# A change to a kernel

A Trainium2 kernel in Tile for eight cores. Each change is traced through the code before it is run; then its result is given, and at the end why.

## The inputs

From the reference program:

~~~python
kernel_name = 'mk_conv_preact_d2_conv_nchw384_r4_f1eb52'
~~~

The reference program's inputs, by name, type and shape, before any split over the cores:

~~~text
x: bfloat16 [32, 96, 56, 56]
L0_conv_weight: bfloat16 [96, 1, 31, 31]
L0_conv_bias_term: bfloat16 [96]
L1_conv_ln1_s: bfloat16 [96]
L1_conv_ln1_b: bfloat16 [96]
L1_conv_wq: bfloat16 [96, 96]
L1_conv_bq: bfloat16 [96]
L1_conv_wk: bfloat16 [96, 96]
L1_conv_bk: bfloat16 [96]
L1_conv_wv: bfloat16 [96, 96]
L1_conv_bv: bfloat16 [96]
L1_conv_wo: bfloat16 [96, 96]
L1_conv_bo: bfloat16 [96]
L1_conv_ln2_s: bfloat16 [96]
L1_conv_ln2_b: bfloat16 [96]
L1_conv_w1: bfloat16 [96, 384]
L1_conv_b1: bfloat16 [384]
L1_conv_w2: bfloat16 [384, 96]
L1_conv_b2: bfloat16 [96]
~~~

## The kernel

This version passes the check below. Parts that the changes do not touch are left out, as marked.

~~~python
import math
from contextlib import ExitStack
from concourse import bass, mybir
from concourse.masks import make_identity
from concourse.replica_groups import get_cc_xor_peer_info
BF = mybir.dt.bfloat16
HF = mybir.dt.float16
F32 = mybir.dt.float32
AF = mybir.ActivationFunctionType
ALU = mybir.AluOpType
AX = mybir.AxisListType
ENG = mybir.EngineType
PSUM = bass.MemoryType.PSUM
ALL = [list(range(8))]
C = 96
HW = 3136
CH = 392
KP = 86
TROWS = 34
TLEN = TROWS * KP
PROWS = 37
def input_shard_spec():
    c = ("core_a", "core_b", "hbm")
    return {"x": (None, c, None, None), "L0_conv_weight": (c, None, None, None), "L0_conv_bias_term": (c,)}
def kernel(tc, ins, outs):
    nc = tc.nc
    x, out = ins["x"], outs[0]
    snd = [nc.dram_tensor(f"snd{h}", [16, 12, HW], HF) for h in range(2)]
    rcv = [nc.dram_tensor(f"rcv{h}", [2, 8, 12, HW], HF) for h in range(2)]
    sms = [nc.dram_tensor(f"sms{h}", [16, 12, 2], F32) for h in range(2)]
    rms = [nc.dram_tensor(f"rms{h}", [2, 8, 12, 2], F32) for h in range(2)]
    gs = [nc.dram_tensor(f"gs{b}", [C, 56, 56], BF) for b in range(4)]
    gr = nc.dram_tensor("gr", [4, 8, C, HW], BF)
    pd = nc.dram_tensor("pd", [12, PROWS, KP], BF)
    with (
        tc.tile_pool(name="cst", bufs=1) as cst,
        tc.tile_pool(name="img", bufs=2) as im,
        tc.tile_pool(name="psS", bufs=1, space=PSUM) as psS,
        tc.tile_pool(name="psM", bufs=2, space=PSUM) as psM,
        tc.tile_pool(name="psO", bufs=2, space=PSUM) as psO,
        tc.collective(replica_groups=ALL, shared_outs=[rcv[0][:], rcv[1][:], rms[0][:], rms[1][:], gr[:]], sems=7) as cc,
    ):
        def mm(shape, dt=F32):
            return psM.tile(shape, dt, name="mm", tag="mm")
        nc.scalar.preload_act_table_set("natural_log_exp_and_others")
        idf = cst.tile([128, 128], F32, name="idf")
        idh = cst.tile([128, 128], HF, name="idh")
        G = {}
        SA = psS.tile([128, 2, 512], F32, name="SA")
        SB = psS.tile([128, 2, 512], F32, name="SB")
        NB = 5
        Vst, Kst, mpd, Qb = [], [], [], []
        for k in range(NB):
            for lst, shape, nm, dt in ((Qb, [128, 408], "Qb", HF), (Kst, [128, 8, 64], "Kst", HF),
                                       (Vst, [128, 4, 12, 32], "Vst", BF), (mpd, [128, 4, 128], "mpd", BF)):
                lst.append(cst.tile(shape, dt, name=f"{nm}{k}"))
        def vit_weights():
            idb = cst.tile([128, 128], BF, name="idb")
            nc.vector.tensor_copy(idb[:], idf[:])
            def load(name, shape, ap=None):
                t_ = cst.tile(shape, BF, name=name)
                nc.gpsimd.dma_start(out=t_[:], in_=ap if ap is not None else ins["L1_conv_" + name][:, :])
                return t_
            def col(name):
                t_ = cst.tile([96, 1], BF, name=name + "_c")
                nc.gpsimd.dma_start(out=t_[:], in_=ins["L1_conv_" + name][:].rearrange("(c o) -> c o", o=1))
                return t_
            wv, wo = (load(n, [96, 96]) for n in ("wv", "wo"))
            wqk = []
            for n in ("q", "k"):
                t_ = cst.tile([97, 96], BF, name="w_" + n)
                nc.gpsimd.dma_start(out=t_[0:96, :], in_=ins["L1_conv_w" + n][:, :])
                nc.gpsimd.dma_start(out=t_[96:97, :], in_=ins["L1_conv_b" + n][:].rearrange("(o c) -> o c", o=1))
                wqk.append(t_)
            w1 = load("w1", [96, 384])
            w2 = load("w2s", [128, 3, 96], ins["L1_conv_w2"][:, :].rearrange("(j p) c -> p j c", p=128))
            b1 = load("b1s", [128, 3], ins["L1_conv_b1"][:].rearrange("(j p) -> p j", p=128))
            s1c, s2c, bvc, boc, b2c, l2b = (col(n) for n in ("ln1_s", "ln2_s", "bv", "bo", "b2", "ln2_b"))
            l1b = cst.tile([97, 1], BF, name="l1b")
            nc.gpsimd.memset(l1b[96:97, :], 1.0)
            nc.gpsimd.dma_start(out=l1b[0:96, :], in_=ins["L1_conv_ln1_b"][:].rearrange("(c o) -> c o", o=1))
            cen = cst.tile([96, 96], F32, name="cen")
            nc.vector.tensor_scalar(out=cen[:], in0=idf[0:96, 0:96], scalar1=-1.0 / 96.0, scalar2=None, op0=ALU.add)
            S96 = math.sqrt(96.0)
            S8 = 1.0 / math.sqrt(8.0)
            def padview(ap):
                return ap.rearrange("p (g z) -> p g z", g=4)[:, :, 0:27].rearrange("p g (i e) -> p g i e", e=9)
            def center(w, s, n, name):
                f = cst.tile([96, n], F32, name=name)
                nc.vector.tensor_scalar(out=f[:], in0=w, scalar1=s[:, 0:1], scalar2=None, op0=ALU.mult)
                p = mm([96, n])
                nc.tensor.matmul(p[:], lhsT=cen[:], rhs=f[:], start=True, stop=True)
                return p
            def padded(w, bias_name, scale, aug, name):
                wp = cst.tile([96, 128], HF, name=name + "p")
                nc.vector.memset(wp[:], 0.0)
                p = center(w[0:96], s1c, 96, name + "f")
                nc.vector.tensor_scalar(out=padview(wp[:])[:, :, :, 0:8], in0=p[:].rearrange("p (g i d) -> p g i d", g=4, i=3),
                                        scalar1=S96 * scale, scalar2=None, op0=ALU.mult)
                wr = cst.tile([97, 128], BF, name=name + "r")
                nc.vector.memset(wr[:], 0.0)
                nc.vector.tensor_copy(padview(wr[:])[:, :, :, 0:8], w[:].rearrange("p (g i d) -> p g i d", g=4, i=3))
                if aug:
                    nc.vector.memset(padview(wr[96:97])[:, :, :, 8:9], 64.0)
                pb = mm([128, 1])
                nc.tensor.matmul(pb[:], lhsT=wr[:], rhs=l1b[:], start=True, stop=True)
                bc = cst.tile([128, 1], F32, name=name + "b")
                nc.vector.tensor_scalar(out=bc[:], in0=pb[:], scalar1=scale, scalar2=None, op0=ALU.mult)
                return wp, bc
            wqp, bq = padded(wqk[0], "bq", S8, False, "q")
            wkp, bk = padded(wqk[1], "bk", 1.0, True, "k")
            wvp = cst.tile([96, 96], HF, name="wvp")
            p = center(wv[:], s1c, 96, "vf")
            nc.vector.tensor_scalar(out=wvp[:], in0=p[:], scalar1=S96, scalar2=None, op0=ALU.mult)
            w1p = cst.tile([96, 384], BF, name="w1p")
            p = center(w1[:], s2c, 384, "w1f")
            nc.vector.tensor_scalar(out=w1p[:], in0=p[:], scalar1=S96, scalar2=None, op0=ALU.mult)
            b1p = cst.tile([128, 3], F32, name="b1p")
# ... lines 119 to 122 left out
            p = mm([96, 1])
            nc.tensor.matmul(p[:], lhsT=wv[:], rhs=l1b[0:96, :], start=True, stop=True)
            vb = cst.tile([96, 1], BF, name="vb")
            nc.vector.tensor_add(vb[:], p[:], bvc[:])
            p = mm([96, 1])
            nc.tensor.matmul(p[:], lhsT=wo[:], rhs=vb[:], start=True, stop=True)
            bop = cst.tile([96, 1], F32, name="bop")
            nc.vector.tensor_add(bop[:], p[:], boc[:])
            b2f = cst.tile([96, 1], F32, name="b2f")
            nc.vector.tensor_copy(b2f[:], b2c[:])
            wop = {}
            for side in range(2):
                for i in range(3):
                    sel = cst.tile([96, 128], BF, name=f"sel{side}{i}")
                    nc.vector.memset(sel[:], 0.0)
                    nc.vector.tensor_copy(sel[:].rearrange("p (g z) -> p g z", g=4)[:, :, 16 * side:16 * side + 8],
                                          idf[0:96, 0:96].rearrange("p (g i d) -> p g i d", g=4, i=3)[:, :, i, :])
                    p = mm([128, 96])
                    nc.tensor.matmul(p[:], lhsT=sel[:], rhs=wo[:], start=True, stop=True)
                    t_ = cst.tile([128, 96], BF, name=f"wop{side}{i}")
                    nc.vector.tensor_copy(t_[:], p[:])
                    wop[side, i] = t_
            s98 = cst.tile([128, 98], BF, name="s98")
            nc.vector.memset(s98[:], 0.0)
            for lo in (0, 64):
                nc.vector.tensor_scalar(out=s98[lo:lo + 49, 49 * lo // 64:49 * lo // 64 + 49], in0=idf[lo:lo + 49, lo:lo + 49],
                                        scalar1=1.0 / 64.0, scalar2=None, op0=ALU.mult)
            msk = cst.tile([128, 3], F32, name="msk")
            for i in range(3):
                nc.vector.tensor_reduce(out=msk[:, i:i + 1], in_=idf[:].rearrange("p (g z) -> p g z", g=4)[:, :, 9 * i:9 * i + 9],
                                        axis=AX.XY, op=ALU.add)
            ones32 = cst.tile([128, 32], BF, name="ones32")
# ... lines 155 to 157 left out
            onec = cst.tile([96, 1], BF, name="onec")
            nc.vector.memset(onec[:], 1.0)
            G.update(locals())
        def exchange(hl):
            inc = cc.remote_dma_broadcast_einops(rcv[hl][:], snd[hl][:], remote_sem=cc.sems[5 + hl],
                                                 rearrange="R (S b) c f -> S b R c f")
            inc += cc.remote_dma_broadcast_einops(rms[hl][:], sms[hl][:], remote_sem=cc.sems[5 + hl],
                                                  rearrange="R (S b) c f -> S b R c f")
            cc.wait_inc(cc.sems[5 + hl], inc, acquire=[rcv[hl][:], rms[hl][:]])
        class Img:
            pass
        IM = {}
        def load_image(bl):
            I = IM[bl] = Img()
            I.bl = bl
            I.t = im.tile([96, HW], HF, name="t", tag="t", bufs=3)
            src = rcv[bl // 2][bl % 2].rearrange("r c f -> (r c) f")
            nc.sync.dma_start(out=I.t[:, 0:53 * 56], in_=src[:, 3 * 56:HW])
            nc.sync.dma_start(out=I.t[:, 53 * 56:HW], in_=src[:, 0:3 * 56])
            I.ms = im.tile([96, 2], F32, name="ms_i", tag="ms_i", bufs=3)
            nc.sync.dma_start(out=I.ms[:], in_=rms[bl // 2][bl % 2].rearrange("r c s -> (r c) s"))
            I.st = {k: im.tile([98, 32, 2], F32, name="lst" + k, tag="lst" + k, bufs=2) for k in "ab"}
            I.r = {}
        def ln_piece(I, k, wr):
            src = I.t if k == "a" else I.t1
            sq = im.tile([96, CH], HF if k == "a" else BF, name="sq", tag="sq" + k)
            nc.vector.tensor_tensor(out=sq[:], in0=src[:, CH * wr:CH * wr + CH], in1=src[:, CH * wr:CH * wr + CH], op=ALU.mult)
            ps = SA[0:98, int(k == "b"), 498:506].rearrange("p (a b) -> p a b", b=2)
            for q in range(4):
                nc.tensor.matmul(ps[:, q, 0:1], lhsT=src[:, CH * wr + 98 * q:CH * wr + 98 * q + 98], rhs=G["onec"][:], start=True, stop=True)
                nc.tensor.matmul(ps[:, q, 1:2], lhsT=sq[:, 98 * q:98 * q + 98], rhs=G["onec"][:], start=True, stop=True)
            nc.vector.tensor_copy(I.st[k][:, 4 * wr:4 * wr + 4, :], ps)
        def ln_fin(I, k):
            s_ = I.st[k]
            a = im.tile([98, 32], F32, name="lna", tag="lna")
            nc.vector.scalar_tensor_tensor(out=a[:], in0=s_[:, :, 0], scalar=-1.0 / 96.0, in1=s_[:, :, 0], op0=ALU.mult, op1=ALU.mult)
            v = im.tile([98, 32], F32, name="lnv", tag="lnv")
            nc.vector.scalar_tensor_tensor(out=v[:], in0=s_[:, :, 1], scalar=96e-6, in1=a[:], op0=ALU.add, op1=ALU.add)
            nc.scalar.activation(a[:], v[:], AF.Ln)
            I.r[k] = im.tile([98, 32], HF, name="lnr", tag="lnr" + k, bufs=2)
            nc.scalar.activation(I.r[k][:], a[:], AF.Exp, scale=-0.5)
        def residual(I):
            mb = im.tile([96, 1], F32, name="mb", tag="mb")
            nc.vector.tensor_add(mb[:], I.ms[:, 0:1], G["b2f"][:])
            I.X = AT[0].tile([96, 56, 56], BF, name="X", tag="X", bufs=2)
            tv = I.t[:].rearrange("p (h w) -> p h w", w=56)
            for a, b, n in ((0, 3, 53), (53, 0, 3)):
                nc.gpsimd.tensor_scalar(out=I.X[:, :, b:b + n], in0=tv[:, :, a:a + n], scalar1=I.ms[:, 1:2], scalar2=mb[:],
                                        op0=ALU.mult, op1=ALU.add)
        def bcast(r, wr):
            p = mm([96, CH])
            for k in range(4):
                nc.tensor.matmul(p[:, 98 * k:98 * k + 98], lhsT=r[:, 4 * wr + k:4 * wr + k + 1].to_broadcast([98, 96]),
                                 rhs=idh[0:98, 0:98], start=True, stop=True)
            return p
        def nat(ap):
            return ap.rearrange("p (r w c) -> p r w c", r=7, w=8)
        def win(ap):
            return ap.rearrange("p (w r c) -> p r w c", r=7, w=8)
        cnt = [0]
        class Chunk:
            def __init__(self, I, wr):
                self.I, self.wr = I, wr
                k_ = cnt[0] % NB
                cnt[0] += 1
                self.V, self.K, self.M, self.Q = Vst[k_], Kst[k_], mpd[k_], Qb[k_]
                self.tt = I.t[:, CH * wr:CH * wr + CH]
                self.P, self.O = {}, {}
            def norm(self):
                p = bcast(self.I.r["a"], self.wr)
                self.hn = im.tile([96, CH], HF, name="hn", tag="hn", bufs=5)
                nc.vector.tensor_tensor(out=win(self.hn[:]), in0=nat(self.tt), in1=nat(p[:]), op=ALU.mult)
            def qk(self):
                p = SA[:, :, 298:494]
                for hf in range(2):
                    nc.tensor.matmul(p[:, hf], lhsT=G["wkp"][:], rhs=self.hn[:, 196 * hf:196 * hf + 196], start=True, stop=True)
                nc.scalar.activation(self.K[:].rearrange("p (h w) k -> p h w k", h=2)[:, :, :, 0:49],
                                     p.rearrange("p h (w k) -> p h w k", k=49), AF.Identity, bias=G["bk"][:], scale=1.0)
                p = mm([128, CH])
                nc.tensor.matmul(p[:], lhsT=G["wqp"][:], rhs=self.hn[:], start=True, stop=True)
                nc.scalar.activation(self.Q[:, 0:CH], p[:], AF.Identity, bias=G["bq"][:], scale=1.0)
                self.KM = im.tile([128, 8, 3, 49], HF, name="KM", tag="KM", bufs=4)
                for i in range(3):
                    nc.gpsimd.tensor_scalar(out=self.KM[:, :, i, :], in0=self.K[:, :, 0:49], scalar1=G["msk"][:, i:i + 1], scalar2=None, op0=ALU.mult)
            def v(self):
                p = mm([128, 4, 96])
                for w in range(8):
                    s0 = 64 * (w % 2)
                    nc.tensor.matmul(p[s0:s0 + 49, w // 2, :], lhsT=self.hn[:, 49 * w:49 * w + 49], rhs=G["wvp"][:], start=True, stop=True)
                for side in range(2):
                    nc.scalar.copy(self.V[64 * side:64 * side + 49, :, :, 16 * side:16 * side + 8],
                                   p[64 * side:64 * side + 49].rearrange("p a (h d) -> p a h d", d=8))
            def scores(self, s, dp, hf, stat, mov):
                for pp in range(2):
                    for side in range(2):
                        w = 4 * dp + 2 * pp + side
                        for gg in range(2):
                            g = 2 * hf + gg
                            nc.tensor.matmul(s[64 * side:64 * side + 64, gg, 147 * pp:147 * pp + 147],
                                             lhsT=stat(g, w), rhs=mov[32 * g:32 * g + 32, w].rearrange("p i k -> p (i k)"),
                                             start=True, stop=True)
                return s
            def s1(self, j):
                dp, hf = divmod(j, 2)
                s = self.scores(SA, dp, hf, lambda g, w: self.Q[32 * g:32 * g + 32, 49 * w:49 * w + 64], self.KM)
                o_ = self.M[:, 2 * dp:2 * dp + 2, :].rearrange("p a (g z) -> p g a z", g=4)[:, 2 * hf:2 * hf + 2, :, 0:27]
                nc.vector.tensor_reduce(out=o_.rearrange("p g a (i e) -> p g a i e", e=9)[:, :, :, :, 8],
                                        in_=s[:, :, 0:294].rearrange("p g (a i k) -> p g a i k", a=2, i=3),
                                        axis=AX.X, op=ALU.max, negate=True)
            def qa(self):
                p = mm([128, CH])
                nc.tensor.matmul(p[:], lhsT=G["wqp"][:], rhs=self.hn[:], start=True, stop=False)
                for a in range(4):
                    nc.tensor.matmul(p[:, 98 * a:98 * a + 98], lhsT=self.M[:, a, :], rhs=G["s98"][:], start=False, stop=(a == 3))
                Qa = im.tile([128, 8, 49], HF, name="Qa", tag="Qa")
                nc.scalar.activation(Qa[:].rearrange("p w k -> p (w k)"), p[:], AF.Identity, bias=G["bq"][:], scale=1.0)
                self.QM = im.tile([128, 8, 3, 49], HF, name="QM", tag="QM", bufs=3)
                for i in range(3):
                    nc.vector.tensor_scalar(out=self.QM[:, :, i, :], in0=Qa[:], scalar1=G["msk"][:, i:i + 1], scalar2=None, op0=ALU.mult)
            def s2(self, j):
                dp, hf = divmod(j, 2)
                s = self.scores(SB, dp, hf, lambda g, w: self.K[32 * g:32 * g + 32, w, :], self.QM)
                self.P[j] = P = AT[0].tile([128, 2, 294], BF, name="P", tag="P", bufs=5)
                nc.scalar.activation(P[:], s[:, :, 0:294], AF.Exp)
            def pv(self, j):
                dp, hf = divmod(j, 2)
                if hf == 0:
                    self.O[dp] = psO.tile([128, 294], F32, name="O", tag="o")
                O, P = self.O[dp], self.P[j]
                for pp in range(2):
                    for i in range(3):
                        o0 = 147 * pp + 49 * i
                        for gg in range(2):
                            g = 2 * hf + gg
                            nc.tensor.matmul(O[32 * g:32 * g + 32, o0:o0 + 49], lhsT=self.V[:, 2 * dp + pp, 3 * g + i, :],
                                             rhs=P[:, gg, o0:o0 + 49], start=True, stop=True)
            def on(self, dp):
                D = SB[:, :, 298:445]
                for h in range(2):
                    for g in range(4):
                        nc.tensor.matmul(D[32 * g:32 * g + 32, h], lhsT=G["ones32"][:], rhs=self.P[2 * dp + g // 2][:, g % 2, 147 * h:147 * h + 147],
                                         start=True, stop=True)
                R = AT[0].tile([128, 294], F32, name="R", tag="R")
                nc.scalar.activation(R[:].rearrange("p (h n) -> p h n", h=2), D, AF.Ln)
                nc.scalar.activation(R[:], R[:], AF.Exp, scale=-1.0)
                if dp == 0:
                    self.On = AT[0].tile([128, 4, 3, 49], BF, name="On", tag="On")
                nc.vector.tensor_tensor(out=self.On[:, 2 * dp:2 * dp + 2].rearrange("p a i k -> p (a i k)"), in0=self.O[dp][:], in1=R[:], op=ALU.mult)
            def wo(self):
                if self.wr == 0:
                    self.I.t1 = AT[0].tile([96, HW], BF, name="t1", tag="t1", bufs=2)
                p = mm([96, CH])
                nc.tensor.matmul(p[:], lhsT=idh[0:96, 0:96], rhs=self.tt, start=True, stop=False)
                pv = p[:].rearrange("p (r a s c) -> p s a r c", r=7, s=2, c=7)
                for side in range(2):
                    for i in range(3):
                        nc.tensor.matmul(pv[:, side], lhsT=G["wop"][side, i][:], rhs=self.On[:, :, i, :].rearrange("p a (r c) -> p a r c", c=7),
                                         start=False, stop=(side == 1 and i == 2))
                nc.scalar.activation(self.I.t1[:, CH * self.wr:CH * self.wr + CH], p[:], AF.Identity, bias=G["bop"][:], scale=1.0)
        N = 32
        L = {}
        hook = [None]
        AT = [None]
        def prehook(m):
            if m < -2:
                for wr in range(4 * m + 16, 4 * m + 20):
                    ln_piece(IM[1], "a", wr)
            if m == -3:
                ln_fin(IM[1], "a")
        hook[0] = prehook
        def do(k, f, *a):
            if 0 <= k < N:
                if k not in L:
                    L[k] = Chunk(IM[k // 8], k % 8)
                getattr(L[k], f)(*a)
        def step(m):
            hook[0](m)
            do(m + 2, "s1", 0)
            do(m, "s2", 0)
            do(m - 1, "pv", 3)
            do(m - 1, "on", 1)
            do(m + 1, "qa")
            do(m + 4, "norm")
            do(m + 2, "s1", 1)
            do(m, "s2", 1)
            do(m, "pv", 0)
            do(m + 4, "qk")
            do(m + 2, "s1", 2)
            do(m, "s2", 2)
            do(m, "pv", 1)
            do(m, "on", 0)
            do(m - 1, "wo")
            do(m + 2, "s1", 3)
            do(m, "s2", 3)
            do(m, "pv", 2)
            do(m + 4, "v")
            if 0 <= m - 2 < N:
                ln_piece(IM[(m - 2) // 8], "b", (m - 2) % 8)
        es = ExitStack()
        cb = es.enter_context(tc.tile_pool(name="cb", bufs=1))
        with tc.tile_pool(name="cv", bufs=1) as cv:
            XN, XH = [], []
            wz = cv.tile([112, PROWS, KP], BF, name="tw", tag="tw", bufs=2)
# ... lines 361 to 364 left out
            for hl in range(2):
                XN.append(cv.tile([128, 6, 784], BF, name=f"XN{hl}"))
                XH.append(cb.tile([128, 6, 784], HF, name=f"XH{hl}"))
            def load_x(hl, eng):
                for k in range(8):
                    ch, q = divmod(k, 4)
                    eng[k % len(eng)].dma_start(out=XN[hl][16 * k:16 * k + 16],
                                                in_=xf[16 * hl:16 * hl + 16, 6 * ch:6 * ch + 6, q * 784:(q + 1) * 784])
            load_x(0, [nc.scalar, nc.gpsimd])
            bcv = cv.tile([112, 12], F32, name="bcv")
            bcb = cv.tile([112, 12], BF, name="bcb")
            nc.gpsimd.dma_start(out=bcb[:], in_=bass.AP(ins["L0_conv_bias_term"], 0, [[0, 112], [1, 12]]))
            TW = cv.tile([112, 12, TROWS, 56], BF, name="TW")
            RUN = (TROWS - 1) * KP + 56
            def load_tw(c):
                tw = cv.tile([112, PROWS, KP], BF, name="tw", tag="tw", bufs=2)
                for a in range(2):
                    src = bass.AP(pd, c * PROWS * KP + a * KP + 15, [[1, 56], [1, RUN]])
                    nc.sync.dma_start(out=tw[56 * a:56 * a + 56].rearrange("p r k -> p (r k)")[:, 0:RUN], in_=src)
                nc.scalar.copy(TW[:, c], tw[:, 0:TROWS, 0:56])
            make_identity(nc, idf[:])
            nc.vector.tensor_copy(idh[:], idf[:])
            rev = cv.tile([112, 112], HF, name="rev")
# ... lines 388 to 390 left out
            red = cv.tile([128, 2, 16], F32, name="red")
            nc.vector.tensor_reduce(out=red[:], in_=idf[:].rearrange("p (c q b) -> p c b q", c=2, q=4), axis=AX.X, op=ALU.add)
            Bq = cb.tile([128, 2, 4, 16], F32, name="Bq")
# ... lines 394 to 396 left out
            def gn_stats(st, tag):
                mv = cb.tile([128, 2, 2], F32, name="mv" + tag)
                for g in range(2):
                    nc.vector.bn_aggr(out=mv[:, g, :], in_=st[:, g].rearrange("p a b -> p (a b)"))
                m2 = cb.tile([128, 2, 1], F32, name="m2" + tag)
# ... lines 402 to 406 left out
                ag = cb.tile([128, 2, 2], F32, name="ag" + tag)
                nc.vector.tensor_copy(ag[:], ps[:])
                nc.vector.tensor_mul(m2[:], ag[:, :, 0:1], ag[:, :, 0:1])
                v1 = cb.tile([128, 2, 1], F32, name="v1" + tag)
                nc.vector.scalar_tensor_tensor(out=v1[:], in0=ag[:, :, 1:2], scalar=1e-5, in1=m2[:], op0=ALU.add, op1=ALU.subtract)
                lv = cb.tile([128, 2, 1], F32, name="lv" + tag)
                nc.scalar.activation(lv[:], v1[:], AF.Ln)
                r1 = cb.tile([128, 2, 1], F32, name="r1" + tag)
                nc.scalar.activation(r1[:], lv[:], AF.Exp, scale=-0.5)
                return ag, lv, r1
            def gn1(hl):
                st = cv.tile([128, 2, 6, 6], F32, name=f"sta{hl}")
                for g in range(2):
                    fl = XN[hl][:, 3 * g:3 * g + 3, :].rearrange("p c f -> p (c f)")
                    for k in range(6):
                        nc.vector.bn_stats(out=st[:, g, k, :], in_=fl[:, k * CH:(k + 1) * CH])
                ag, _, r1 = gn_stats(st, f"a{hl}")
                for g in range(2):
                    nc.vector.tensor_scalar(out=XH[hl][:, 3 * g:3 * g + 3, :], in0=XN[hl][:, 3 * g:3 * g + 3, :],
                                            scalar1=ag[:, g, 0:1], scalar2=r1[:, g, :], op0=ALU.subtract, op1=ALU.mult)
            XT, YT, ST2 = {}, {}, {}
            x1 = {}
            def c_in(hl, cp):
# ... lines 430 to 432 left out
                for ch in range(2):
                    xt = cv.tile([112, 28, 16], HF, name="xt", tag="xt", bufs=4)
                    o_ = xt[:].rearrange("p (q j) b -> p q j b", q=4)
                    i_ = pt[:, :, 64 * ch:64 * ch + 64].rearrange("p j (q b) -> p q j b", q=4)
                    if ch:
                        nc.vector.tensor_copy(o_, i_)
                    else:
                        nc.scalar.copy(o_, i_)
                    XT[hl, cp, ch] = xt
            def c_mm(hl, cp, ch):
                c = 6 * ch + cp
                xt = XT.pop((hl, cp, ch))
                po = psO.tile([112, 28, 16], F32, name="po", tag="o")
                order = [0] + [s * k for k in range(1, 9) for s in (1, -1)]
                for n, d in enumerate(order):
                    lo, hi = max(0, -d), min(28, 28 - d)
                    nc.tensor.matmul(po[:, lo:hi, :], lhsT=TW[:, c, 2 * d + 16:2 * d + 18, :].rearrange("p r k -> p (r k)"),
                                     rhs=xt[:, lo + d:hi + d, :], start=(n == 0), stop=(n == 16))
                yt = cv.tile([112, 7, 4, 16], HF, name="yt", tag="yt", bufs=4)
                nc.scalar.activation(yt[:].rearrange("p j q b -> p q j b"), po[:].rearrange("p (q j) b -> p q j b", q=4),
                                     AF.Identity, bias=bcv[:, c:c + 1], scale=1.0 / 16.0)
                YT[hl, cp, ch] = yt
            def c_out(hl, cp):
                pz = mm([128, 7, 112], HF)
                for ch in range(2):
                    yt = YT.pop((hl, cp, ch))
                    for j in range(7):
                        nc.tensor.transpose(pz[64 * ch:64 * ch + 64, j, :], yt[:, j].rearrange("p q b -> p (q b)"), rev[:])
                if cp == 0:
                    x1[hl] = cb.tile([128, 6, 784], F32, name="x1", tag="x1")
                    ST2[hl] = cb.tile([128, 2, 6, 6], F32, name=f"stb{hl}")
                nc.vector.scalar_tensor_tensor(out=x1[hl][:, cp, :], in0=pz[:].rearrange("p j f -> p (j f)"),
                                               scalar=16.0, in1=XN[hl][:, cp, :], op0=ALU.mult, op1=ALU.add)
                for k in range(2):
                    nc.vector.bn_stats(out=ST2[hl][:, cp // 3, 2 * (cp % 3) + k, :], in_=x1[hl][:, cp, CH * k:CH * k + CH])
            def c_fin(hl):
                ag, lv, r1 = gn_stats(ST2[hl], f"b{hl}")
                ms = cb.tile([128, 2, 3, 2], F32, name=f"ms{hl}")
                sd = cb.tile([128, 2, 1], F32, name=f"sd{hl}")
                nc.scalar.activation(sd[:], lv[:], AF.Exp, scale=0.5)
                T = XH[hl][:].rearrange("p c (h w) -> p c h w", w=56)
# ... lines 474 to 493 left out
            for n, (hl, cp) in enumerate(steps):
# ... lines 495 to 508 left out
                if n == 1:
                    vit_weights()
                if n == 2:
                    for t_ in Qb + Kst + Vst + mpd:
                        nc.gpsimd.memset(t_[:], 0.0)
                if n == 8:
                    load_image(0)
                    load_image(1)
                if n in (9, 10):
                    for wr in range(4 * n - 36, 4 * n - 32):
                        ln_piece(IM[0], "a", wr)
                if n == 10:
                    ln_fin(IM[0], "a")
                    step(-4)
                if n == 11:
# ... lines 524 to 529 left out
        with es, tc.tile_pool(name="at", bufs=2) as at:
# ... lines 531 to 534 left out
            class Mlp:
                def __init__(self, I, wr):
                    self.I, self.wr = I, wr
                    self.tt = I.t1[:, CH * wr:CH * wr + CH]
                def a(self):
                    p = bcast(self.I.r["b"], self.wr)
                    self.h = at.tile([96, CH], BF, name="h2", tag="h2")
                    nc.vector.tensor_tensor(out=self.h[:], in0=self.tt, in1=p[:], op=ALU.mult)
                def b(self):
                    self.Gt = at.tile([128, 3, CH], BF, name="Gt", tag="Gt")
                    for j in range(3):
                        p = SB[:, j, 0:CH] if j < 2 else mm([128, CH])[:]
                        nc.tensor.matmul(p, lhsT=w1p[:, 128 * j:128 * j + 128], rhs=self.h[:], start=True, stop=True)
                        nc.scalar.activation(self.Gt[:, j, :], p, AF.Gelu_apprx_tanh, bias=b1p[:, j:j + 1], scale=1.0)
                def c(self):
                    wr, X = self.wr, self.I.X
                    p = psO.tile([96, CH], F32, name="po2", tag="o")
                    nc.tensor.matmul(p[:], lhsT=idb[0:96, 0:96], rhs=self.tt, start=True, stop=False)
                    for j in range(3):
                        nc.tensor.matmul(p[:], lhsT=w2[:, j, :], rhs=self.Gt[:, j, :], start=False, stop=(j == 2))
                    o_ = at.tile([96, 7, 56], BF, name="oc", tag="oc", bufs=4)
                    pv = p[:].rearrange("p (r w) -> p r w", r=7)
                    for a, b, n in ((0, 3, 53), (53, 0, 3)):
                        nc.vector.tensor_tensor(out=o_[:, :, b:b + n], in0=pv[:, :, a:a + n], in1=X[:, 7 * wr:7 * wr + 7, b:b + n], op=ALU.add)
                    bl = self.I.bl
                    b = 16 * (bl // 2) + bl % 2
                    for eng, dst in ((nc.sync, gs[bl][:]), (nc.sync, out[b])):
                        if wr < 7:
                            eng.dma_start(out=dst[:, 7 * wr + 3:7 * wr + 10, :], in_=o_[:])
                        else:
                            eng.dma_start(out=dst[:, 52:56, :], in_=o_[:, 0:4, :])
                            eng.dma_start(out=dst[:, 0:3, :], in_=o_[:, 4:7, :])
            PARTS = {0: [(3, 59)], 1: [(3, 59)], 2: [(3, 59)], 3: [(3, 31), (31, 59)]}
            SEM = {}
# ... lines 569 to 571 left out
            def segs(part):
                a, b = part
                return [(a, b)] if b <= 56 else [(a, 56), (0, b - 56)]
            def rows(ap, a, b):
                return ap.rearrange("... h w -> ... (h w)")[..., a * 56:b * 56]
            def mlp(bl):
                L = [Mlp(IM[bl], wr) for wr in range(8)]
                N = len(L)
                for m in range(-2, N):
                    if m + 2 < N:
                        L[m + 2].a()
                    if 0 <= m + 1 < N:
                        L[m + 1].b()
                    if m >= 0:
                        L[m].c()
                        for part in PARTS[bl]:
                            if part[1] == 7 * m + 10:
                                send(bl, part)
                if bl < 3:
                    nc.scalar.preload_act_table_set("natural_log_exp_and_others")
            def send(bl, part):
                sem = SEM[bl, part]
                for arm in tc.SwitchCoreId([ENG.Pool], n=128):
                    rk = arm.logical % 8
                    if rk == 0:
                        cc.wait_entry_barrier(synchronizes=[])
                        continue
                    p_ = get_cc_xor_peer_info(arm.logical, rk)
                    for a, b in segs(part):
                        cc.remote_dma(gr[bl, rk][:, a * 56:b * 56], gs[bl][:].rearrange("c h w -> c (h w)")[:, a * 56:b * 56], remote_sem=sem,
                                      pid=p_.peer_pid, routing_id=p_.peer_routing_id, dma_engine_mask=p_.peer_dma_mask)
            def receive(bl, part):
                sem = SEM[bl, part]
                for arm in tc.SwitchCoreId([ENG.Pool, ENG.SP], n=128):
                    rk = arm.logical % 8
                    if rk == 0:
                        total = sum(bin(get_cc_xor_peer_info(arm.logical + i, i).peer_dma_mask).count("1") for i in range(1, 8))
                        cc.wait_inc(sem, total * len(segs(part)), acquire=[gr[bl]])
                        half = out[16 * (bl // 2):16 * (bl // 2) + 16].rearrange("(r k) c h w -> k r c (h w)", k=2)
                        for a, b in segs(part):
                            nc.sync.dma_start(out=half[bl % 2, 1:][:, :, a * 56:b * 56], in_=gr[bl, 1:][:, :, a * 56:b * 56])
            def mainhook(m):
                for i in (2, 3):
# ... lines 615 to 617 left out
                    if 1 <= z <= 8:
                        ln_piece(IM[i], "a", z - 1)
                    if z == 8:
                        ln_fin(IM[i], "a")
                for i in range(4):
                    if m == 8 * i + 5:
                        residual(IM[i])
                    if m == 8 * i + 10 and i < 3:
                        ln_fin(IM[i], "b")
                        mlp(i)
                if m == 20:
# ... lines 629 to 634 left out
            with tc.manual_schedule(engines={ENG.Activation}):
                for m in range(0, N + 2):
                    step(m)
            ln_fin(IM[3], "b")
            mlp(3)
            for part in PARTS[3]:
                receive(3, part)
~~~

## The check

Each version is built for the chip and then run in the instruction-level simulator with its race detector on. The run must end, and the outputs must be finite and agree with the reference within bounds. A version can fail by a data race, a semaphore race, a deadlock, NaN or inf, wrong values, a read of memory that it has not written, or a refusal by the build. The simulator fills memory that was never written with NaN and refuses most reads of bytes that still belong to an earlier tile. Tile gives a tile its slot at its first write; tiles of one tag take their slots in the order in which the code first writes them, while other ready work may be reordered; a deadlock over slots is found when the kernel is built. The race detector takes semaphore waits and drains, with what follows from them, as order. Queue order serves between TensorE's matmuls and transposes, except in the row-tile case below; on another engine it does not order a compute instruction's write after an earlier compute instruction's read, whatever the distance. It also counts as data races, when nothing orders them, two engines on one PSUM bank and 32-partition quadrant, reads included; two matmuls from different row tiles of one tiling mode into one bank and quadrant; and two Pool instructions in which different Q7 cores both read or both write the same 16 partitions, the cores being counted from each operand's start partition. A wait on an engine's compute instruction covers its earlier compute instructions. Most reads of SBUF or PSUM bytes last written under another tensor's name are refused, padding included.

## Change 1, to the kernel above

~~~diff
--- before.py
+++ after.py
@@ -49,10 +49,10 @@
         SA = psS.tile([128, 2, 512], F32, name="SA")
         SB = psS.tile([128, 2, 512], F32, name="SB")
         NB = 5
-        Vst, Kst, mpd, Qb = [], [], [], []
+        Vst, Kst, mpd, Qb, Hn = [], [], [], [], []
         for k in range(NB):
             for lst, shape, nm, dt in ((Qb, [128, 408], "Qb", HF), (Kst, [128, 8, 64], "Kst", HF),
-                                       (Vst, [128, 4, 12, 32], "Vst", BF), (mpd, [128, 4, 128], "mpd", BF)):
+                                       (Vst, [128, 4, 12, 32], "Vst", BF), (mpd, [128, 4, 128], "mpd", BF), (Hn, [96, 8, 64], "Hn", HF)):
                 lst.append(cst.tile(shape, dt, name=f"{nm}{k}"))
         def vit_weights():
             idb = cst.tile([128, 128], BF, name="idb")
@@ -86,10 +86,10 @@
             def padview(ap):
                 return ap.rearrange("p (g z) -> p g z", g=4)[:, :, 0:27].rearrange("p g (i e) -> p g i e", e=9)
             def center(w, s, n, name):
-                f = cst.tile([96, n], F32, name=name)
-                nc.vector.tensor_scalar(out=f[:], in0=w, scalar1=s[:, 0:1], scalar2=None, op0=ALU.mult)
+                f = im.tile([96, 384], F32, name="fw", tag="fw", bufs=1)[:, 0:n]
+                nc.vector.tensor_scalar(out=f, in0=w, scalar1=s[:, 0:1], scalar2=None, op0=ALU.mult)
                 p = mm([96, n])
-                nc.tensor.matmul(p[:], lhsT=cen[:], rhs=f[:], start=True, stop=True)
+                nc.tensor.matmul(p[:], lhsT=cen[:], rhs=f, start=True, stop=True)
                 return p
             def padded(w, bias_name, scale, aug, name):
                 wp = cst.tile([96, 128], HF, name=name + "p")
@@ -133,7 +133,7 @@
             wop = {}
             for side in range(2):
                 for i in range(3):
-                    sel = cst.tile([96, 128], BF, name=f"sel{side}{i}")
+                    sel = im.tile([96, 128], BF, name="sel", tag="sel")
                     nc.vector.memset(sel[:], 0.0)
                     nc.vector.tensor_copy(sel[:].rearrange("p (g z) -> p g z", g=4)[:, :, 16 * side:16 * side + 8],
                                           idf[0:96, 0:96].rearrange("p (g i d) -> p g i d", g=4, i=3)[:, :, i, :])
@@ -181,7 +181,7 @@
         def ln_piece(I, k, wr):
             src = I.t if k == "a" else I.t1
             sq = im.tile([96, CH], HF if k == "a" else BF, name="sq", tag="sq" + k)
-            nc.vector.tensor_tensor(out=sq[:], in0=src[:, CH * wr:CH * wr + CH], in1=src[:, CH * wr:CH * wr + CH], op=ALU.mult)
+            nc.scalar.activation(sq[:], src[:, CH * wr:CH * wr + CH], AF.Square)
             ps = SA[0:98, int(k == "b"), 498:506].rearrange("p (a b) -> p a b", b=2)
             for q in range(4):
                 nc.tensor.matmul(ps[:, q, 0:1], lhsT=src[:, CH * wr + 98 * q:CH * wr + 98 * q + 98], rhs=G["onec"][:], start=True, stop=True)
@@ -196,14 +196,14 @@
             nc.scalar.activation(a[:], v[:], AF.Ln)
             I.r[k] = im.tile([98, 32], HF, name="lnr", tag="lnr" + k, bufs=2)
             nc.scalar.activation(I.r[k][:], a[:], AF.Exp, scale=-0.5)
-        def residual(I):
-            mb = im.tile([96, 1], F32, name="mb", tag="mb")
-            nc.vector.tensor_add(mb[:], I.ms[:, 0:1], G["b2f"][:])
-            I.X = AT[0].tile([96, 56, 56], BF, name="X", tag="X", bufs=2)
-            tv = I.t[:].rearrange("p (h w) -> p h w", w=56)
-            for a, b, n in ((0, 3, 53), (53, 0, 3)):
-                nc.gpsimd.tensor_scalar(out=I.X[:, :, b:b + n], in0=tv[:, :, a:a + n], scalar1=I.ms[:, 1:2], scalar2=mb[:],
-                                        op0=ALU.mult, op1=ALU.add)
+        def residual(I, wr):
+            if wr == 0:
+                I.mb = im.tile([96, 1], F32, name="mb", tag="mb")
+                nc.vector.tensor_add(I.mb[:], I.ms[:, 0:1], G["b2f"][:])
+                I.X = AT[0].tile([96, HW], BF, name="X", tag="X", bufs=2)
+            sl = slice(CH * wr, CH * wr + CH)
+            nc.gpsimd.tensor_scalar(out=I.X[:, sl], in0=I.t[:, sl], scalar1=I.ms[:, 1:2], scalar2=I.mb[:], op0=ALU.mult, op1=ALU.add)
+            nc.gpsimd.tensor_tensor(out=I.X[:, sl], in0=I.X[:, sl], in1=I.t1[:, sl], op=ALU.add)
         def bcast(r, wr):
             p = mm([96, CH])
             for k in range(4):
@@ -220,82 +220,72 @@
                 self.I, self.wr = I, wr
                 k_ = cnt[0] % NB
                 cnt[0] += 1
-                self.V, self.K, self.M, self.Q = Vst[k_], Kst[k_], mpd[k_], Qb[k_]
+                self.V, self.K, self.M, self.Q, self.hn = Vst[k_], Kst[k_], mpd[k_], Qb[k_], Hn[k_]
                 self.tt = I.t[:, CH * wr:CH * wr + CH]
                 self.P, self.O = {}, {}
             def norm(self):
                 p = bcast(self.I.r["a"], self.wr)
-                self.hn = im.tile([96, CH], HF, name="hn", tag="hn", bufs=5)
-                nc.vector.tensor_tensor(out=win(self.hn[:]), in0=nat(self.tt), in1=nat(p[:]), op=ALU.mult)
+                nc.vector.tensor_tensor(out=self.hn[:, :, 0:49].rearrange("p w (r c) -> p r w c", c=7), in0=nat(self.tt), in1=nat(p[:]), op=ALU.mult)
             def qk(self):
                 p = SA[:, :, 298:494]
                 for hf in range(2):
-                    nc.tensor.matmul(p[:, hf], lhsT=G["wkp"][:], rhs=self.hn[:, 196 * hf:196 * hf + 196], start=True, stop=True)
+                    nc.tensor.matmul(p[:, hf], lhsT=G["wkp"][:], rhs=self.hn[:, 4 * hf:4 * hf + 4, 0:49], start=True, stop=True)
                 nc.scalar.activation(self.K[:].rearrange("p (h w) k -> p h w k", h=2)[:, :, :, 0:49],
                                      p.rearrange("p h (w k) -> p h w k", k=49), AF.Identity, bias=G["bk"][:], scale=1.0)
                 p = mm([128, CH])
-                nc.tensor.matmul(p[:], lhsT=G["wqp"][:], rhs=self.hn[:], start=True, stop=True)
+                nc.tensor.matmul(p[:], lhsT=G["wqp"][:], rhs=self.hn[:, :, 0:49], start=True, stop=True)
                 nc.scalar.activation(self.Q[:, 0:CH], p[:], AF.Identity, bias=G["bq"][:], scale=1.0)
                 self.KM = im.tile([128, 8, 3, 49], HF, name="KM", tag="KM", bufs=4)
                 for i in range(3):
                     nc.gpsimd.tensor_scalar(out=self.KM[:, :, i, :], in0=self.K[:, :, 0:49], scalar1=G["msk"][:, i:i + 1], scalar2=None, op0=ALU.mult)
             def v(self):
                 p = mm([128, 4, 96])
-                for w in range(8):
-                    s0 = 64 * (w % 2)
-                    nc.tensor.matmul(p[s0:s0 + 49, w // 2, :], lhsT=self.hn[:, 49 * w:49 * w + 49], rhs=G["wvp"][:], start=True, stop=True)
+                for a in range(4):
+                    nc.tensor.matmul(p[:, a, :], lhsT=self.hn[:, 2 * a:2 * a + 2, :].rearrange("p w k -> p (w k)"), rhs=G["wvp"][:], start=True, stop=True)
                 for side in range(2):
                     nc.scalar.copy(self.V[64 * side:64 * side + 49, :, :, 16 * side:16 * side + 8],
                                    p[64 * side:64 * side + 49].rearrange("p a (h d) -> p a h d", d=8))
-            def scores(self, s, dp, hf, stat, mov):
-                for pp in range(2):
+            def scores(self, s, j, stat, mov):
+                for g in range(4):
                     for side in range(2):
-                        w = 4 * dp + 2 * pp + side
-                        for gg in range(2):
-                            g = 2 * hf + gg
-                            nc.tensor.matmul(s[64 * side:64 * side + 64, gg, 147 * pp:147 * pp + 147],
-                                             lhsT=stat(g, w), rhs=mov[32 * g:32 * g + 32, w].rearrange("p i k -> p (i k)"),
-                                             start=True, stop=True)
+                        w = 2 * j + side
+                        nc.tensor.matmul(s[64 * side:64 * side + 64, g // 2, 147 * (g % 2):147 * (g % 2) + 147],
+                                         lhsT=stat(g, w), rhs=mov[32 * g:32 * g + 32, w].rearrange("p i k -> p (i k)"),
+                                         start=True, stop=True)
                 return s
             def s1(self, j):
-                dp, hf = divmod(j, 2)
-                s = self.scores(SA, dp, hf, lambda g, w: self.Q[32 * g:32 * g + 32, 49 * w:49 * w + 64], self.KM)
-                o_ = self.M[:, 2 * dp:2 * dp + 2, :].rearrange("p a (g z) -> p g a z", g=4)[:, 2 * hf:2 * hf + 2, :, 0:27]
-                nc.vector.tensor_reduce(out=o_.rearrange("p g a (i e) -> p g a i e", e=9)[:, :, :, :, 8],
-                                        in_=s[:, :, 0:294].rearrange("p g (a i k) -> p g a i k", a=2, i=3),
+                s = self.scores(SA, j, lambda g, w: self.Q[32 * g:32 * g + 32, 49 * w:49 * w + 64], self.KM)
+                o_ = self.M[:, j, :].rearrange("p (b g z) -> p b g z", b=2, g=2)[:, :, :, 0:27]
+                nc.vector.tensor_reduce(out=o_.rearrange("p b g (i e) -> p b g i e", e=9)[:, :, :, :, 8],
+                                        in_=s[:, :, 0:294].rearrange("p b (g i k) -> p b g i k", g=2, i=3),
                                         axis=AX.X, op=ALU.max, negate=True)
             def qa(self):
                 p = mm([128, CH])
-                nc.tensor.matmul(p[:], lhsT=G["wqp"][:], rhs=self.hn[:], start=True, stop=False)
                 for a in range(4):
-                    nc.tensor.matmul(p[:, 98 * a:98 * a + 98], lhsT=self.M[:, a, :], rhs=G["s98"][:], start=False, stop=(a == 3))
+                    nc.tensor.matmul(p[:, 98 * a:98 * a + 98], lhsT=self.M[:, a, :], rhs=G["s98"][:], start=True, stop=True)
                 Qa = im.tile([128, 8, 49], HF, name="Qa", tag="Qa")
-                nc.scalar.activation(Qa[:].rearrange("p w k -> p (w k)"), p[:], AF.Identity, bias=G["bq"][:], scale=1.0)
+                nc.vector.tensor_tensor(out=Qa[:].rearrange("p w k -> p (w k)"), in0=p[:], in1=self.Q[:, 0:CH], op=ALU.add)
                 self.QM = im.tile([128, 8, 3, 49], HF, name="QM", tag="QM", bufs=3)
                 for i in range(3):
                     nc.vector.tensor_scalar(out=self.QM[:, :, i, :], in0=Qa[:], scalar1=G["msk"][:, i:i + 1], scalar2=None, op0=ALU.mult)
             def s2(self, j):
-                dp, hf = divmod(j, 2)
-                s = self.scores(SB, dp, hf, lambda g, w: self.K[32 * g:32 * g + 32, w, :], self.QM)
+                s = self.scores(SB, j, lambda g, w: self.K[32 * g:32 * g + 32, w, :], self.QM)
                 self.P[j] = P = AT[0].tile([128, 2, 294], BF, name="P", tag="P", bufs=5)
                 nc.scalar.activation(P[:], s[:, :, 0:294], AF.Exp)
             def pv(self, j):
-                dp, hf = divmod(j, 2)
-                if hf == 0:
+                dp, pp = divmod(j, 2)
+                if pp == 0:
                     self.O[dp] = psO.tile([128, 294], F32, name="O", tag="o")
                 O, P = self.O[dp], self.P[j]
-                for pp in range(2):
-                    for i in range(3):
-                        o0 = 147 * pp + 49 * i
-                        for gg in range(2):
-                            g = 2 * hf + gg
-                            nc.tensor.matmul(O[32 * g:32 * g + 32, o0:o0 + 49], lhsT=self.V[:, 2 * dp + pp, 3 * g + i, :],
-                                             rhs=P[:, gg, o0:o0 + 49], start=True, stop=True)
+                for i in range(3):
+                    for g in range(4):
+                        nc.tensor.matmul(O[32 * g:32 * g + 32, 147 * pp + 49 * i:147 * pp + 49 * i + 49], lhsT=self.V[:, j, 3 * g + i, :],
+                                         rhs=P[:, g // 2, 147 * (g % 2) + 49 * i:147 * (g % 2) + 49 * i + 49], start=True, stop=True)
             def on(self, dp):
                 D = SB[:, :, 298:445]
                 for h in range(2):
                     for g in range(4):
-                        nc.tensor.matmul(D[32 * g:32 * g + 32, h], lhsT=G["ones32"][:], rhs=self.P[2 * dp + g // 2][:, g % 2, 147 * h:147 * h + 147],
+                        nc.tensor.matmul(D[32 * g:32 * g + 32, h], lhsT=G["ones32"][:], rhs=self.P[2 * dp + h][:, g // 2, 147 * (g % 2):147 * (g % 2) + 147],
                                          start=True, stop=True)
                 R = AT[0].tile([128, 294], F32, name="R", tag="R")
                 nc.scalar.activation(R[:].rearrange("p (h n) -> p h n", h=2), D, AF.Ln)
@@ -307,13 +297,13 @@
                 if self.wr == 0:
                     self.I.t1 = AT[0].tile([96, HW], BF, name="t1", tag="t1", bufs=2)
                 p = mm([96, CH])
-                nc.tensor.matmul(p[:], lhsT=idh[0:96, 0:96], rhs=self.tt, start=True, stop=False)
                 pv = p[:].rearrange("p (r a s c) -> p s a r c", r=7, s=2, c=7)
                 for side in range(2):
                     for i in range(3):
                         nc.tensor.matmul(pv[:, side], lhsT=G["wop"][side, i][:], rhs=self.On[:, :, i, :].rearrange("p a (r c) -> p a r c", c=7),
-                                         start=False, stop=(side == 1 and i == 2))
-                nc.scalar.activation(self.I.t1[:, CH * self.wr:CH * self.wr + CH], p[:], AF.Identity, bias=G["bop"][:], scale=1.0)
+                                         start=(i == 0), stop=(i == 2))
+                nc.vector.scalar_tensor_tensor(out=self.I.t1[:, CH * self.wr:CH * self.wr + CH], in0=p[:], scalar=G["bop"][:], in1=self.tt,
+                                               op0=ALU.add, op1=ALU.add)
         N = 32
         L = {}
         hook = [None]
@@ -353,6 +343,7 @@
             do(m + 4, "v")
             if 0 <= m - 2 < N:
                 ln_piece(IM[(m - 2) // 8], "b", (m - 2) % 8)
+                residual(IM[(m - 2) // 8], (m - 2) % 8)
         es = ExitStack()
         cb = es.enter_context(tc.tile_pool(name="cb", bufs=1))
         with tc.tile_pool(name="cv", bufs=1) as cv:
@@ -448,7 +439,7 @@
                     lo, hi = max(0, -d), min(28, 28 - d)
                     nc.tensor.matmul(po[:, lo:hi, :], lhsT=TW[:, c, 2 * d + 16:2 * d + 18, :].rearrange("p r k -> p (r k)"),
                                      rhs=xt[:, lo + d:hi + d, :], start=(n == 0), stop=(n == 16))
-                yt = cv.tile([112, 7, 4, 16], HF, name="yt", tag="yt", bufs=4)
+                yt = cv.tile([112, 7, 4, 16], HF, name="yt", tag="yt", bufs=3)
                 nc.scalar.activation(yt[:].rearrange("p j q b -> p q j b"), po[:].rearrange("p (q j) b -> p q j b", q=4),
                                      AF.Identity, bias=bcv[:, c:c + 1], scale=1.0 / 16.0)
                 YT[hl, cp, ch] = yt
@@ -509,7 +500,7 @@
                 if n == 1:
                     vit_weights()
                 if n == 2:
-                    for t_ in Qb + Kst + Vst + mpd:
+                    for t_ in Hn + Qb + Kst + Vst + mpd:
                         nc.gpsimd.memset(t_[:], 0.0)
                 if n == 8:
                     load_image(0)
@@ -547,15 +538,15 @@
                         nc.tensor.matmul(p, lhsT=w1p[:, 128 * j:128 * j + 128], rhs=self.h[:], start=True, stop=True)
                         nc.scalar.activation(self.Gt[:, j, :], p, AF.Gelu_apprx_tanh, bias=b1p[:, j:j + 1], scale=1.0)
                 def c(self):
-                    wr, X = self.wr, self.I.X
+                    wr = self.wr
+                    xv = self.I.X[:, CH * wr:CH * wr + CH].rearrange("p (r w) -> p r w", r=7)
                     p = psO.tile([96, CH], F32, name="po2", tag="o")
-                    nc.tensor.matmul(p[:], lhsT=idb[0:96, 0:96], rhs=self.tt, start=True, stop=False)
                     for j in range(3):
-                        nc.tensor.matmul(p[:], lhsT=w2[:, j, :], rhs=self.Gt[:, j, :], start=False, stop=(j == 2))
+                        nc.tensor.matmul(p[:], lhsT=w2[:, j, :], rhs=self.Gt[:, j, :], start=(j == 0), stop=(j == 2))
                     o_ = at.tile([96, 7, 56], BF, name="oc", tag="oc", bufs=4)
                     pv = p[:].rearrange("p (r w) -> p r w", r=7)
                     for a, b, n in ((0, 3, 53), (53, 0, 3)):
-                        nc.vector.tensor_tensor(out=o_[:, :, b:b + n], in0=pv[:, :, a:a + n], in1=X[:, 7 * wr:7 * wr + 7, b:b + n], op=ALU.add)
+                        nc.vector.tensor_tensor(out=o_[:, :, b:b + n], in0=pv[:, :, a:a + n], in1=xv[:, :, a:a + n], op=ALU.add)
                     bl = self.I.bl
                     b = 16 * (bl // 2) + bl % 2
                     for eng, dst in ((nc.sync, gs[bl][:]), (nc.sync, out[b])):
@@ -620,8 +611,6 @@
                     if z == 8:
                         ln_fin(IM[i], "a")
                 for i in range(4):
-                    if m == 8 * i + 5:
-                        residual(IM[i])
                     if m == 8 * i + 10 and i < 3:
                         ln_fin(IM[i], "b")
                         mlp(i)
~~~

### Trace

1. Hunks, in the diff's order.
 - `Hn`: five [96, 8, 64] HF tiles in `cst`, in place of the `hn` tag.
 - `center`: scratch `fw` in `im`, one slot. `sel`: tag in `im`, two slots.
 - `ln_piece`: the square moves from VectorE to ScalarE.
 - `residual`: per window row, flat `X`, adds `t1` on Pool.
 - `norm`, `qk`, `v`: padded `hn` views; `v` makes 128-column weights.
 - `scores`, `s1`, `s2`: j is now a window pair, g runs over 4; banks of `SA` and `SB` are re-indexed.
 - `qa`: the projection is dropped and `Q` added by VectorE.
 - `pv`, `on`: indices follow the new `P` layout.
 - `wo`, `Mlp.c`: identity matmul dropped.
 - `step`: a `residual` call; the calls in `mainhook` go.
 - `yt`: bufs 4 to 3. The memset list gains `Hn`.

2. `Hn` slots. `do(m + 4, "norm")` takes slot (m+4)%5, last used by chunk m-1. Chunk 0 has slot 0, chunk 5 slot 0 at step 1, chunk 31 slot 1. `hn` is now read only by `qk` and `v` of its own step, since `qa` reads `Q`. Are columns 49..63 written before `v` reads 2a:2a+2 whole? `for t_ in Hn + Qb + Kst + Vst + mpd: nc.gpsimd.memset(t_[:], 0.0)` at n == 2 precedes `step(-4)` at n == 10, and `norm` writes only 0:49. Written, under the same name.

3. `v`: lhsT is 96 x 128, output `p[:, a, :]` 128 x 96. Column 64*side + q is window 2a+side, matching the old s0. The four start flags in one bank clear bits, not data, and nothing accumulates across a. The copies read rows 0..48 and 64..112. Correct values.

4. `center` and `sel`: one `fw` slot is written by VectorE, read by the matmul, then rewritten; each use finishes without needing the next. The `mm` result is consumed before two further `mm` writes. No cycle appears.

5. `ln_piece`: ScalarE writes `sq` from SBUF; Square is an ordinary activation. Under `manual_schedule` ScalarE keeps code order. At step m it needs `t1` of chunk m-2, written by VectorE in step m-1's `wo`, whose ScalarE inputs are earlier. That closes without a loop.

6. `residual`: at step m it handles chunk m-2. Image 0 runs at m = 2..9, and `mlp(0)` is called by the hook of m = 10, so all eight slices precede the reads. `t1` slice 0 is written at step 1, read at step 2. `I.mb` and `I.X` are set at wr 0. Image 3's last slice is at m = 33, the last step, before `mlp(3)`. Pool operands all lie in SBUF and start at partition 0, so each Q7 core meets its own 16 partitions. `xv[:, :, a:a + n]` is the rolled frame, the same a as `pv`. The sum t*s + mb + t1 replaces the removed identity. Values agree.

7. `scores`: before, one call had `for gg in range(2): g = 2 * hf + gg` with the output at `s[..., gg, ...]`. For hf = 0, bank 0 saw only row tile g = 0 and bank 1 only g = 1; for hf = 1, g = 2 and g = 3. The reader between two calls (`tensor_reduce` or the Exp) separated the row tiles of one bank.
 After: `s[64 * side:64 * side + 64, g // 2, 147 * (g % 2):...]`.
 - g = 0, side 0: SBUF rows 0..31, bank 0, partitions 0..63, columns 0..146.
 - g = 0, side 1: rows 0..31, bank 0, partitions 64..127.
 - g = 1, side 0: rows 32..63, bank 0, partitions 0..63, columns 147..293.
 - g = 1, side 1: rows 32..63, bank 0, partitions 64..127.
 - g = 2 and g = 3: rows 64..95 and 96..127, both into bank 1.
 Each bank of `SA` is 512 fp32 = 2 KiB, so the middle index is the bank. Does anything order the first matmul against the third?

8. Both have 32 contraction rows and 64 output columns, hence one tiling mode, row tiles 0 and 32, quadrants 0 and 1 of one bank. The only thing between them is another matmul. No other engine reads until all eight are issued. The columns are disjoint, and no data dependency asks for a wait. The Trainium skill's PSUM page says different row tiles cannot access one bank at the same time and software must synchronise them, and that such writes raise the collision error at four or more columns; here there are 147. The TensorE page has matmuls on different row groups run concurrently, a few ns apart. Queue order, by the check's own statement, does not serve between matmuls from different row tiles of one tiling mode into one bank and quadrant. This is a race in every `s1` call (`SA`) and every `s2` call (`SB`).

9. Does a semaphore happen to fall between them? The operands `Q`, `KM` or `K`, `QM` are complete before the call's first matmul, and a wait on those producers orders nothing between two matmuls. The finding stands, met at `do(m + 2, "s1", 0)` for chunk 0 at m = -2.

10. `s1`, `qa`: `M[:, j, :]` viewed as b, g, z gives g = 2b+g, matching bank and column half. `qa` reads all four a. The matmul products are BF with BF; `nc.vector.tensor_tensor` has one PSUM input and one SBUF input, legal. `Q` already carries `bq`, its slot 8 is zero, so the max lands alone. `Q` of slot k is rewritten only at the `qk` of chunk k+5, after `qa`.

11. `pv` and `on`: `P[:, g // 2, 147 * (g % 2) + 49 * i]` matches; `O` columns 147*pp + 49*i stay pair-major; `D[..., h]` takes `P[2 * dp + h]`, available after `pv` of both. These use all 128 rows, so the column tiles share one row span and raise no row-tile conflict.

12. `wo`: start at i = 0 of side 1 clears bits of side 0, whose sum is already complete, so its data stays. VectorE reads one PSUM operand plus `tt` and the `bop` scalar. `Mlp.c` starts at j = 0. Both are sound.

13. `yt` with three slots: `c_mm` writes and `c_out` pops two. The order of `steps` is partly left out, so this is not judged. SBUF does not grow: `Hn` adds 5120 bytes and the old `hn` ring gives back 4000, while `fw` and `sel` shrink.

14. Weighing: index and value changes hold. The certain fault is step 8, where two row tiles write one bank and quadrant with nothing between, on every schedule. Forecast: the race detector reports a PSUM data race between score matmuls g = 0 and g = 1 in `SA`.

Verdict before the run: it fails with a data race (chance of passing: 4 in 100).

### Result

The version failed with a data race.

~~~text
concourse.bass_interp.WorkerRaceCondition: Worker process crashed during simulation: 1 (exit code 1), 2 (exit code 1), 3 (exit code 1), 4 (exit code 1), 5 (exit code 1), 6 (exit code 1), 7 (exit code 1), 8 (exit code 1)
Worker 1 raised bass_rust.PsumBankConflict: PSUM bank conflict (core 0): PE WRITE(SA_115) and the earlier PE WRITE(SA_115) both use PSUM bank 0, partitions 0-31, and nothing orders them: the earlier instruction is PE instruction #1655 and engine PE is only synchronized with PE instructions through #1617. PSUM collision: two Tensor Engine matmuls from different row tiles (stationary operands at SBUF partitions 0 and 32, tiling mode 32x64) write the same PSUM bank quadrant (partitions 0-63 and 0-63) without ordering. The PE array runs different row tiles of one tiling mode concurrently; on trn2  [cut]
Prior Instruction I-1623 :  PE Matmult wait:S[Pool_88]>=33 out=[dt.float32@SA_115_set:[[1024, 64], [1, 147]]] in=[dt.float16@KM_1461_set:[[1176, 32], [1, 147]], dt.float16@Qb0_117_set:[[408, 32], [1, 64]]] start_tensor_calc=True stop_tensor_calc=True tile_size=(32, 64) tile_position=(0, 0) ldweights=False  layer=timed_kernel
Current Instruction I-1625 :  PE Matmult out=[dt.float32@SA_115_set+147:[[1024, 64], [1, 147]]] in=[dt.float16@KM_1461_set+37632:[[1176, 32], [1, 147]], dt.float16@Qb0_117_set+13056:[[408, 32], [1, 64]]] start_tensor_calc=True stop_tensor_calc=True tile_size=(32, 64) tile_position=(32, 0) ldweights=False  layer=timed_kernel
Prior Instruction Traceback:
File "kernel.py", line 517, in kernel
step(-2)
File "kernel.py", line 325, in step
do(m + 2, "s1", 0)
File "kernel.py", line 322, in do
getattr(L[k], f)(*a)
File "kernel.py", line 257, in s1
s = self.scores(SA, j, lambda g
~~~

## Trying a fix

Step 8 found this fault. The message is its pair for chunk 0 at `step(-2)`: I-1623 is g = 0 (tile position (0, 0)), I-1625 is g = 1 (position (32, 0), offset 147), both in `SA` bank 0; PE is synchronized only through #1617, short of #1655.

~~~diff
--- before.py
+++ after.py
@@ -246,6 +246,6 @@
                     nc.scalar.copy(self.V[64 * side:64 * side + 49, :, :, 16 * side:16 * side + 8],
                                    p[64 * side:64 * side + 49].rearrange("p a (h d) -> p a h d", d=8))
-            def scores(self, s, j, stat, mov):
-                for g in range(4):
+            def scores(self, s, j, e, stat, mov):
+                for g in (e, e + 2):
                     for side in range(2):
                         w = 2 * j + side
@@ -255,9 +255,10 @@
                 return s
             def s1(self, j):
-                s = self.scores(SA, j, lambda g, w: self.Q[32 * g:32 * g + 32, 49 * w:49 * w + 64], self.KM)
-                o_ = self.M[:, j, :].rearrange("p (b g z) -> p b g z", b=2, g=2)[:, :, :, 0:27]
-                nc.vector.tensor_reduce(out=o_.rearrange("p b g (i e) -> p b g i e", e=9)[:, :, :, :, 8],
-                                        in_=s[:, :, 0:294].rearrange("p b (g i k) -> p b g i k", g=2, i=3),
-                                        axis=AX.X, op=ALU.max, negate=True)
+                for h in range(2):
+                    s = self.scores(SA, j, h, lambda g, w: self.Q[32 * g:32 * g + 32, 49 * w:49 * w + 64], self.KM)
+                    o_ = self.M[:, j, :].rearrange("p (b g z) -> p b g z", b=2, g=2)[:, :, h, 0:27]
+                    nc.vector.tensor_reduce(out=o_.rearrange("p b (i e) -> p b i e", e=9)[:, :, :, 8],
+                                            in_=s[:, :, 147 * h:147 * h + 147].rearrange("p b (i k) -> p b i k", i=3),
+                                            axis=AX.X, op=ALU.max, negate=True)
             def qa(self):
                 p = mm([128, CH])
@@ -270,7 +271,8 @@
                     nc.vector.tensor_scalar(out=self.QM[:, :, i, :], in0=Qa[:], scalar1=G["msk"][:, i:i + 1], scalar2=None, op0=ALU.mult)
             def s2(self, j):
-                s = self.scores(SB, j, lambda g, w: self.K[32 * g:32 * g + 32, w, :], self.QM)
                 self.P[j] = P = AT[0].tile([128, 2, 294], BF, name="P", tag="P", bufs=5)
-                nc.scalar.activation(P[:], s[:, :, 0:294], AF.Exp)
+                for h in range(2):
+                    s = self.scores(SB, j, h, lambda g, w: self.K[32 * g:32 * g + 32, w, :], self.QM)
+                    nc.scalar.activation(P[:, :, 147 * h:147 * h + 147], s[:, :, 147 * h:147 * h + 147], AF.Exp)
             def pv(self, j):
                 dp, pp = divmod(j, 2)
~~~

Each pass issues only g = h and h + 2, one row tile per bank. The reduce or Exp then reads both banks, and Tile's bank-level order makes the next pass wait for it, despite disjoint columns. Values, the `P` layout and space are unchanged. Each call now has two readers instead of one. The build already passed, so slots fit; the remaining risk is a later fault that the first hid, such as in the left-out image loads. Chance of passing: 82 in 100.

The patched version passed the check.

The pass, from a run not made on a chip, confirms that no two row tiles in `scores` now meet in a bank without a read between, in `SA` and in `SB`. The patch cures the fault. The cost is more ordering: within a call, the matmuls of `g` = 1 and 3 wait for the reduce or Exp that reads `g` = 0 and 2. Per chunk `s1` issues eight reduces where four served, and `s2` eight Exps where four served. No other printed place needs mending. The hunks were tested only together.

## Why change 1 failed

The deciding rule is in the check and on the Trainium skill's PSUM page: different row tiles of one tiling mode must not write one bank and quadrant without synchronisation between them. Before the change, each call gave a bank one row tile, `g = 2 * hf + gg` at bank `gg`, and the `tensor_reduce` or Exp read it before the next call brought another.

A chip would be harmed: the page reports the collision error for such writes at four or more columns, and these have 147.

The trace in hindsight. Steps 7 and 8 decided it, and the result confirms the pair and the place. `SB` in `s2` had the same shape by the code, but the failing run did not get that far. Step 9's point agrees with the message: the earlier matmul carries a Pool wait and the later one none, and that wait on a producer of operands does not order these two matmuls.

Step 13 left the `yt` slots open because `steps` is partly left out; the patched version keeps that hunk unchanged, so its pass settles the doubt for the check. The pass also agrees with steps 2 to 6, with the `pv` and `on` indices of step 11 and with step 12, whose hunks all remain. Step 10's mapping g = 2b + g stands too, though `s1` now takes it one column half at a time. The trace named no second fault, and the pass shows none.

To carry over. When a loop over 32-row operand slices is re-nested, list for each PSUM bank and quadrant which row tiles of one tiling mode write it, and what makes the later one wait for the earlier. A read by another engine, with the later matmul waiting for it, is one such order; disjoint columns and queue order are not.
